# A change to a kernel

A Trainium2 kernel in raw Bass. Each change is traced through the code before it is run; then its result is given, and at the end why.

## The inputs

From the reference program:

~~~python
kernel_name = 'mk_adaln_ffn_d1_seqx_r2_4e4282'
~~~

The reference program's inputs, by name, type and shape:

~~~text
x: float32 [8, 512, 512]
cond_256: float32 [8, 128]
L0_cond_q_right: float32 [4, 128]
L0_cond_spectral_gate: float32 [1, 1, 1, 128]
L0_ffn_gate_w: float32 [8, 512]
L0_ffn_w1: float32 [8, 512, 512]
L0_ffn_w2: float32 [8, 512, 512]
~~~

## The kernel

This version passes the check below.

~~~python
import numpy as np
from contextlib import ExitStack
import concourse.bass as bass
from concourse import mybir
FP32 = mybir.dt.float32
F32R = mybir.dt.float32r
FP16 = mybir.dt.float16
U32 = mybir.dt.uint32
I32 = mybir.dt.int32
ALU = mybir.AluOpType
ACT = mybir.ActivationFunctionType
AX = mybir.AxisListType
P = 128
B, T_SEQ, D = 8, 512, 512
N = B * T_SEQ
NT = N // P
E, F = 8, 512
CAP = N // E
C4 = D // P
F4 = F // P
S4 = CAP // P
LAST = E - 1
TG = 512
NG = N // TG
TPG = TG // P
CHUNKS = ((0, 8), (8, 16), (16, 24), (24, 32))
GW = 32
XRING = 4
KV, KA = 4, 3
KT = KV + KA
ROUNDS = 8
TC = P // E
KEY_MID = 0.5
NR = NT + 1
SPARE = CAP
NEPS = 1e-8
THRESHOLD = 0.9
KEY_ULP = 2.0 ** -24
CF, NCF = {}, 0
for _name, _width in (("ident", P), ("sel", E), ("signA", 16), ("signB", 16), ("slot", S4), ("start", KT), ("need", KT),
                      ("step", ROUNDS * KT), ("offset", ROUNDS * KT)):
    CF[_name] = (NCF, NCF + _width)
    NCF += _width
CH, NCH = {}, 0
for _name, _width in (("iota", CAP), ("ones", P), ("chunks", P), ("lower", P), ("levels", E * E), ("diff", P), ("shift", P),
                      ("nwrap", P), ("wrap", P), ("rowbase", 2)):
    CH[_name] = (NCH, NCH + _width)
    NCH += _width
QA, QB, QG = 13, 29, 45
NQ = QG + E * C4
SA = [[1, -1, -1, -1], [1, 1, -1, 1], [1, 1, 1, -1], [1, -1, 1, 1]]
SB = [[1, 1, 1, 1], [-1, 1, -1, 1], [-1, 1, 1, -1], [-1, -1, 1, 1]]
def build(nc, xt_d, x_d, small_d, w1_d, w2_d, cf_d, ch_d, out_d):
    probs_d = nc.dram_tensor("probs_scratch", (N * E, 1), FP32, kind="Internal").ap()
    ctx = ExitStack()
    with ctx:
        ctx.enter_context(nc.allow_low_precision(reason="counts up to 256 are exact in float16"))
        def sb(name, shape, dt=FP32):
            return ctx.enter_context(nc.sbuf_tensor(name, shape, dt))
        def sem(name):
            return ctx.enter_context(nc.semaphore(name))
        cf = sb("cf", [P, NCF])
        ch = sb("ch", [P, NCH], FP16)
        small = sb("small", [P, NQ])
        cfv = lambda k: cf[:, CF[k][0]:CF[k][1]]
        chv = lambda k: ch[:, CH[k][0]:CH[k][1]]
        sq = sb("sq", [P, 12])
        nrm = sb("nrm", [P, 12])
        facA = sb("facA", [P, 4, 4])
        facB = sb("facB", [P, 4, 4])
        ham = sb("ham", [P, 4, 4, 4])
        rot = sb("rot", [P, 4, 4])
        gprod = sb("gprod", [P, C4, E, C4])
        gfold = sb("gfold", [P, C4, GW])
        region = sb("region", [P, XRING * C4 * TG])
        xt = region[:, :].rearrange("p (r c n) -> p r c n", r=XRING, c=C4)
        lev = sb("lev", [P, NT, E, E], FP16)
        tk = lambda name: sb(name, [P, NT, E])
        cent, prob, rank, csum, arank, key = (tk(n) for n in ("cent", "prob", "rank", "csum", "arank", "key"))
        ulp = csum
        height = cent[:, :, :].bitcast(FP16)[:, :, 0:E]
        rmax = sb("rmax", [P, NT])
        rsum = sb("rsum", [P, NT])
        lowlev = sb("lowlev", [P, E, E])
        rstar = sb("rstar", [P, E])
        keys = sb("keys", [P, N // TC])
        hits = region[:, 0:KT * N // TC // 2].bitcast(FP16).rearrange("p (k n) -> p k n", k=KT)
        base = sb("base", [P, 2, KT])
        thr = sb("thr", [P, 2, KT])
        nxt = sb("nxt", [P, KT])
        cnt = sb("cnt", [P, 2, KT], FP16)
        passed = sb("passed", [P, KT])
        best = sb("best", [P, 1])
        tb = sb("tb", [P, E])
        mask = sb("mask", [P, E, 2, NT], FP16)
        seg = sb("seg", [P, E * 2 * NT], FP16)
        incl = sb("incl", [P, E, 2, NT], FP16)
        rows = sb("rows", [P, E, 2, NR], FP16)
        begin = sb("begin", [P, E, 2])
        after = [sb(f"after{i}", [P, 2, CAP], FP16) for i in range(2)]
        before_slot = sb("before_slot", [P, S4, NT], FP16)
        tabf = sb("tabf", [P, S4])
        tabg = sb("tabg", [P, S4])
        tabx = sb("tabx", [P, S4])
        scat = sb("scat", [P, E, S4], U32)
        gath = sb("gath", [P, E, S4], U32)
        pidx = sb("pidx", [P, E, S4], U32)
        w1raw = sb("w1raw", [P, 2, C4, F])
        w2raw = sb("w2raw", [P, F4, D])
        w1rot = sb("w1rot", [P, C4, F])
        w1h = [sb(f"w1h{i}", [P, C4, F], F32R) for i in range(2)]
        w1l = [sb(f"w1l{i}", [P, C4, F], F32R) for i in range(2)]
        w2h = [sb(f"w2h{i}", [P, F4, D], F32R) for i in range(2)]
        w2l = [sb(f"w2l{i}", [P, F4, D], F32R) for i in range(2)]
        xg = [sb("xg", [P, S4, D])[:, :, :], region[:, 0:S4 * D].rearrange("p (s d) -> p s d", s=S4)]
        xh = sb("xh", [P, C4, CAP], F32R)
        xl = sb("xl", [P, C4, CAP], F32R)
        hf = sb("hf", [P, 2, CAP])
        hh = sb("hh", [P, F4, CAP], F32R)
        hl = sb("hl", [P, F4, CAP], F32R)
        score = sb("score", [P, 2, S4])
        ysb = sb("ysb", [P, S4, D])
        warm = sb("warm", [P, 1])
        before = xg[0][:, 0:2, :].rearrange("p s d -> p (s d)").rearrange("p (t e f) -> p t e f", e=E, f=E)
        mass = xg[0][:, 2:4, :].rearrange("p s d -> p (s d)").rearrange("p (t e f) -> p t e f", e=E, f=E)
        parts = hf[:, :, 0:P]
        diag = ysb[:, :, :].rearrange("p s d -> p (s d)").rearrange("p (q c) -> p q c", c=P)
        bank = [ctx.enter_context(nc.psum_tensor(f"bank{i}", [P, 512], FP32)) for i in range(8)]
        xbank, hbank, ybank = bank[0:2], bank[2:4], bank[4:6]
        vbank = bank[6][:, 0:S4 * NR].rearrange("p (s r) -> p s r", r=NR)
        x0bank = lambda s: bank[(0, 1, 4, 5)[s]][:, :].rearrange("p (c n) -> p c n", c=C4)
        pbank, lbank, rbank = bank[1:3], [bank[i] for i in (0, 3, 5, 7)], bank[4]
        fbank, kbank, cbank, obank, dbank = [bank[i] for i in (6, 0, 3, 5)], bank[7], bank[1:3], bank[3], bank[7]
        HALF = CAP // 2
        halved = lambda a, n: a[:, 2 * (n % 2):2 * (n % 2) + 2, HALF * (n // 2):HALF * (n // 2 + 1)]
        tiled = lambda a, e, n: halved(a, n) if e == 0 else a[:, n, :]
        paired = lambda a, e: a.rearrange("p (f n) -> p f n", f=2) if e == 0 else a
        starts_of = lambda n, e0, e1: (obank[:, 0:2 * (e1 - e0)] if n == 0 else
                                       dbank[:, 512 - 2 * (e1 - e0):512]).rearrange("p (e m) -> p e m", m=2)
        small_in, cf_in, ch_in = sem("small_in"), sem("cf_in"), sem("ch_in")
        xt_in = [sem(f"xt_in{i}") for i in range(XRING)]
        w1_in = [sem(f"w1_in{i}") for i in range(2)]
        w2_in = sem("w2_in")
        out_base, probs_out = sem("out_base"), sem("probs_out")
        squares, roots = sem("squares"), sem("roots")
        rot_ready, diag_ready, fold_mm = sem("rot_ready"), sem("diag_ready"), sem("fold_mm")
        gate_folded, parts_mm, parts_ev, logits_mm = sem("gate_folded"), sem("parts_mm"), sem("parts_ev"), sem("logits_mm")
        dve_step = sem("dve_step")
        centred, exped, prob_ready = sem("centred"), sem("exped"), sem("prob_ready")
        lev_ready, lev_mm = sem("lev_ready"), sem("lev_mm")
        key_ready, key_mm = sem("key_ready"), sem("key_mm")
        thr_ready, cnt_v, cnt_a, cnt_mm = sem("thr_ready"), sem("cnt_v"), sem("cnt_a"), sem("cnt_mm")
        base_ready, tb_mm = sem("base_ready"), sem("tb_mm")
        incl_ready, off_mm, rows_mm, rows_ready, begin_ready = (
            sem(n) for n in ("incl_ready", "off_mm", "rows_mm", "rows_ready", "begin_ready"))
        after_ready, v_mm, gath_ready, slots_ready = (sem(n) for n in ("after_ready", "v_mm", "gath_ready", "slots_ready"))
        xg_in = [[sem(f"xg_in{b}{i}") for i in range(S4)] for b in range(2)]
        score_in = [sem(f"score_in{i}") for i in range(2)]
        xt_mm, x_hi, x_lo = sem("xt_mm"), sem("x_hi"), sem("x_lo")
        w1_term, w1_rot, w1_hi, w1_lo = sem("w1_term"), sem("w1_rot"), sem("w1_hi"), sem("w1_lo")
        w2_hi, w2_lo = sem("w2_hi"), sem("w2_lo")
        h_mm, h_act, h_hi, h_lo = sem("h_mm"), sem("h_act"), sem("h_hi"), sem("h_lo")
        y_mm, y_ev = sem("y_mm"), sem("y_ev")
        added = [sem(f"added{i}") for i in range(S4)]
        block = ctx.enter_context(nc.Block())
        @block.sync
        def _(sp):
            sp.dma_start(small[:, :], small_d).then_inc(small_in, 16)
            def load_x(g):
                if g >= XRING:
                    sp.wait_ge(parts_mm, g - XRING + 1)
                sp.dma_start(xt[:, g % XRING], xt_d[g]).then_inc(xt_in[g % XRING], 16)
            def load_w1(e):
                if e >= 2:
                    sp.wait_ge(w1_rot, C4 * (e - 1))
                sp.dma_start(w1raw[:, e % 2], w1_d[e]).then_inc(w1_in[e % 2], 16)
            def load_w2(e):
                if e >= 1:
                    sp.wait_ge(w2_lo, e)
                if e == 1:
                    sp.wait_ge(xt_mm, S4)
                sp.dma_start(w2raw[:, :, :], w2_d[e]).then_inc(w2_in, 16)
            sp.dma_start(cf[:, :], cf_d).then_inc(cf_in, 16)
            load_x(0)
            load_x(1)
            sp.dma_start(ch[:, :], ch_d).then_inc(ch_in, 16)
            for g in range(2, NG):
                load_x(g)
            load_w1(0)
            load_w1(1)
            load_w2(0)
            sp.dma_start(out_d[0:N, :], x_d).then_inc(out_base, 16)
            sp.dma_start(out_d[N:N + SPARE, :], x_d[0:SPARE, :]).then_inc(out_base, 16)
            sp.wait_ge(prob_ready, len(CHUNKS))
            sp.dma_start(probs_d.rearrange("(p n) o -> p (n o)", p=P),
                         prob[:, :, :].rearrange("p t e -> p (t e)")).then_inc(probs_out, 16)
            for e in range(1, E):
                load_w2(e)
                if e + 1 < E:
                    load_w1(e + 1)
            for s in range(S4):
                sp.wait_ge(added[s], 16 * E)
        @block.gpsimd
        def _(pool):
            def gather_x(e):
                pool.wait_ge(gath_ready, e + 1)
                if e >= 2:
                    pool.wait_ge(xt_mm, C4 * (e - 1))
                for s in range(S4):
                    pool.indirect_dma_start(xg[e % 2][:, s, :], None, x_d,
                                            bass.IndirectOffsetOnAxis(gath[:, e, s:s + 1], 0)).then_inc(xg_in[e % 2][s], 16)
            def gather_scores(e):
                pool.wait_ge(slots_ready, e + 1)
                if e >= 2:
                    pool.wait_ge(y_ev, S4 * (e - 1))
                for s in range(S4):
                    pool.indirect_dma_start(score[:, e % 2, s:s + 1], None, probs_d,
                                            bass.IndirectOffsetOnAxis(pidx[:, e, s:s + 1], 0)).then_inc(score_in[e % 2], 16)
            def scatter(e, s):
                if 1 <= e < LAST and s == 0:
                    for k in range(S4):
                        pool.wait_ge(added[k], 16 * e)
                pool.wait_ge(y_ev, S4 * e + s + 1)
                pool.indirect_dma_start(out_d, bass.IndirectOffsetOnAxis(scat[:, e, s:s + 1], 0), ysb[:, s, :], None,
                                        compute_op=ALU.add if e < LAST else ALU.bypass).then_inc(added[s], 16)
            def gather_sums():
                pool.wait_ge(xt_mm, C4 * LAST)
                for k in range(S4):
                    pool.wait_ge(added[k], 16 * LAST)
                for s in range(S4):
                    pool.indirect_dma_start(xg[E % 2][:, s, :], None, out_d,
                                            bass.IndirectOffsetOnAxis(scat[:, LAST, s:s + 1], 0)).then_inc(xg_in[E % 2][s], 16)
            pool.wait_ge(probs_out, 16)
            gather_x(0)
            gather_x(1)
            gather_scores(0)
            gather_scores(1)
            pool.wait_ge(out_base, 32)
            for e in range(E):
                if e == LAST:
                    gather_sums()
                if e + 2 < E:
                    gather_x(e + 2)
                for s in range(S4):
                    scatter(e, s)
                if e + 2 < E:
                    gather_scores(e + 2)
        @block.scalar
        def _(act):
            act.wait_ge(squares, 1)
            nc.scalar.activation(nrm[:, 4:6], nrm[:, 2:4], ACT.Sqrt).then_inc(roots, 1)
            def w1_first(e, j):
                if j == 0:
                    act.wait_ge(w1_in[e % 2], 16 * (e // 2 + 1))
                    act.wait_ge(w1_lo, C4 * e)
                nc.scalar.activation(w1rot[:, j, :], w1raw[:, e % 2, 0, :], ACT.Copy, scale=rot[:, j, 0:1]).then_inc(w1_term, 1)
            def w1_high(e, j):
                act.wait_ge(w1_rot, C4 * e + j + 1)
                if e >= 2:
                    act.wait_ge(h_mm, F4 * (e - 1))
                nc.scalar.activation(w1h[e % 2][:, j, :], w1rot[:, j, :], ACT.Copy).then_inc(w1_hi, 1)
            def w2_high(e):
                act.wait_ge(w2_in, 16 * (e + 1))
                if e >= 2:
                    act.wait_ge(y_mm, S4 * (e - 1))
                nc.scalar.activation(w2h[e % 2][:, :, :], w2raw[:, :, :], ACT.Copy).then_inc(w2_hi, 1)
            def x_high(e, j):
                act.wait_ge(xt_mm, C4 * e + j + 1)
                nc.scalar.activation(xh[:, j, :], xbank[j % 2][:, :], ACT.Copy).then_inc(x_hi, 1)
            def x_high0(s):
                act.wait_ge(xt_mm, s + 1)
                nc.scalar.activation(xh[:, :, s * P:(s + 1) * P], x0bank(s), ACT.Copy).then_inc(x_hi, 1)
            def hidden(e, f):
                n = F4 * e + f
                act.wait_ge(h_mm, n + 1)
                if n >= 2:
                    act.wait_ge(h_lo, n - 1)
                nc.scalar.activation(hf[:, n % 2, :], hbank[n % 2][:, :], ACT.Gelu).then_inc(h_act, 1)
                act.wait_ge(h_act, n + 1)
                if e >= 1:
                    act.wait_ge(y_mm, S4 * e)
                nc.scalar.activation(tiled(hh, e, f), paired(hf[:, n % 2, :], e), ACT.Copy).then_inc(h_hi, 1)
            def y_out(e, s):
                n = S4 * e + s
                act.wait_ge(y_mm, n + 1)
                if s == 0:
                    act.wait_ge(score_in[e % 2], 16 * S4 * (e // 2 + 1))
                if e >= 1:
                    act.wait_ge(added[s], 16 * e)
                nc.scalar.activation(ysb[:, s, :], ybank[n % 2][:, :], ACT.Copy,
                                     scale=score[:, e % 2, s:s + 1]).then_inc(y_ev, 1)
            act.wait_ge(cf_in, 16)
            nc.scalar.activation(warm[:, :], cfv("ident")[:, 0:1], ACT.Exp)
            def diagonal(j):
                if j == 0:
                    act.wait_ge(rot_ready, 1)
                for i in range(C4):
                    last = nc.scalar.activation(diag[:, j * C4 + i, :], cfv("ident"), ACT.Copy, scale=rot[:, j, i:i + 1])
                last.then_inc(diag_ready, 1)
            def part_out(g):
                act.wait_ge(parts_mm, g + 1)
                if g >= 2:
                    act.wait_ge(logits_mm, g - 1)
                nc.scalar.activation(parts[:, g % 2, :], pbank[g % 2][:, 0:P], ACT.Copy).then_inc(parts_ev, 1)
            def exp(c):
                lo, hi = CHUNKS[c]
                act.wait_ge(centred, c + 1)
                nc.scalar.activation(cent[:, lo:hi], cent[:, lo:hi], ACT.Exp).then_inc(exped, 1)
            def w1_folded(j):
                act.wait_ge(fold_mm, j + 1)
                nc.scalar.activation(w1rot[:, j, :], fbank[j][:, :], ACT.Copy).then_inc(w1_rot, 1)
            def rows_out(n, e0, e1):
                act.wait_ge(rows_mm, n + 1)
                w = e1 - e0
                nc.scalar.activation(rows[:, e0:e1, :, 0:NT],
                                     dbank[:, 0:2 * w * NT].rearrange("p (e m t) -> p e m t", m=2, t=NT),
                                     ACT.Copy).then_inc(rows_ready, 1)
                if n == 1:
                    nc.scalar.activation(begin[:, e0:e1], starts_of(n, e0, e1), ACT.Copy).then_inc(begin_ready, 1)
            g = 0
            for c, (_, hi) in enumerate(CHUNKS):
                while g < hi // TPG:
                    if g < C4:
                        diagonal(g)
                    part_out(g)
                    g += 1
                exp(c)
            w1_folded(0)
            w1_high(0, 0)
            for r in range(ROUNDS):
                act.wait_ge(thr_ready, r + 1)
                if r >= 2:
                    act.wait_ge(cnt_mm, r - 1)
                for k in range(KV, KT):
                    last = nc.scalar.activation(hits[:, k, :], keys[:, :], ACT.Sign, bias=thr[:, r % 2, k:k + 1],
                                                accum_out=cnt[:, r % 2, k:k + 1])
                last.then_inc(cnt_a, 1)
                if r == 1:
                    w1_folded(1)
                    w1_high(0, 1)
                if r == ROUNDS // 2 + 1:
                    w1_folded(2)
                    w1_high(0, 2)
            w1_folded(3)
            w1_high(0, 3)
            rows_out(0, 0, 2)
            w2_high(0)
            nc.scalar.activation(warm[:, :], cfv("ident")[:, 0:1], ACT.Gelu)
            x_high0(0)
            x_high0(1)
            rows_out(1, 2, E)
            x_high0(2)
            w1_first(1, 0)
            for e in range(E):
                more = e + 1 < E
                hidden(e, 0)
                if e == 0:
                    x_high0(3)
                if more:
                    w1_first(e + 1, 1)
                hidden(e, 1)
                if more:
                    w1_high(e + 1, 0)
                hidden(e, 2)
                if more:
                    w1_high(e + 1, 1)
                    w1_first(e + 1, 2)
                hidden(e, 3)
                if more:
                    x_high(e + 1, 0)
                    x_high(e + 1, 1)
                    w1_first(e + 1, 3)
                    w1_high(e + 1, 2)
                    y_out(e, 0)
                    x_high(e + 1, 2)
                    x_high(e + 1, 3)
                    w1_high(e + 1, 3)
                    y_out(e, 1)
                    w2_high(e + 1)
                    y_out(e, 2)
                    if e + 2 < E:
                        w1_first(e + 2, 0)
                    y_out(e, 3)
        @block.vector
        def _(dve):
            steps = [0]
            def then(ins):
                steps[0] += 1
                ins.then_inc(dve_step, 1)
                dve.wait_ge(dve_step, steps[0])
            def rotate_w1(e, j):
                dst = w1rot[:, j, :]
                dve.wait_ge(w1_term, C4 * (e - 1) + j + 1)
                for i in range(1, C4):
                    ins = nc.vector.scalar_tensor_tensor(dst, w1raw[:, e % 2, i, :], rot[:, j, i:i + 1], dst,
                                                         ALU.mult, ALU.add)
                    if i < C4 - 1:
                        then(ins)
                ins.then_inc(w1_rot, 1)
            def w1_low(e, j0, j1):
                dve.wait_ge(w1_hi, C4 * e + j1)
                nc.vector.tensor_tensor(w1l[e % 2][:, j0:j1, :], w1rot[:, j0:j1, :], w1h[e % 2][:, j0:j1, :].bitcast(FP32),
                                        ALU.subtract).then_inc(w1_lo, j1 - j0)
            def w2_low(e):
                dve.wait_ge(w2_hi, e + 1)
                nc.vector.tensor_tensor(w2l[e % 2][:, :, :], w2raw[:, :, :], w2h[e % 2][:, :, :].bitcast(FP32),
                                        ALU.subtract).then_inc(w2_lo, 1)
            def x_low(e, j):
                dve.wait_ge(x_hi, C4 * e + j + 1)
                nc.vector.tensor_tensor(xl[:, j, :], xbank[j % 2][:, :], xh[:, j, :].bitcast(FP32),
                                        ALU.subtract).then_inc(x_lo, 1)
            def x_low0(s):
                dve.wait_ge(x_hi, s + 1)
                nc.vector.tensor_tensor(xl[:, :, s * P:(s + 1) * P], x0bank(s), xh[:, :, s * P:(s + 1) * P].bitcast(FP32),
                                        ALU.subtract).then_inc(x_lo, 1)
            def h_low(e, f):
                n = F4 * e + f
                dve.wait_ge(h_hi, n + 1)
                nc.vector.tensor_tensor(tiled(hl, e, f), paired(hf[:, n % 2, :], e), tiled(hh, e, f).bitcast(FP32),
                                        ALU.subtract).then_inc(h_lo, 1)
            def slots_after(e):
                if e < 2:
                    dve.wait_ge(off_mm, 1)
                    first = starts_of(0, 0, 2)[:, e]
                else:
                    dve.wait_ge(begin_ready, 1)
                    dve.wait_ge(v_mm, e - 1)
                    first = begin[:, e]
                for m in range(2):
                    last = nc.vector.tensor_scalar(after[e % 2][:, m, :], chv("iota"), first[:, m:m + 1], None, ALU.is_ge)
                last.then_inc(after_ready, 1)
            def slot_tables(e):
                dve.wait_ge(v_mm, e + 1)
                then(nc.vector.tensor_tensor(before_slot[:, :, :], vbank[:, :, 0:NT],
                                             cfv("slot").unsqueeze(2).to_broadcast([P, S4, NT]), ALU.is_le))
                then(nc.vector.tensor_reduce(tabg[:, :], before_slot[:, :, :], AX.X, ALU.add))
                then(nc.vector.tensor_tensor(tabf[:, :], tabg[:, :], vbank[:, :, NT], ALU.add))
                nc.vector.tensor_scalar(gath[:, e, :], tabf[:, :], float(N - 1), None, ALU.min).then_inc(gath_ready, 1)
                then(nc.vector.tensor_scalar(tabg[:, :], tabf[:, :], float(N - 1), None, ALU.min))
                nc.vector.tensor_scalar(pidx[:, e, :], tabg[:, :], float(E), float(e), ALU.mult, ALU.add)
                then(nc.vector.scalar_tensor_tensor(tabx[:, :], tabf[:, :], float(N), cfv("slot"), ALU.is_ge, ALU.mult))
                nc.vector.tensor_tensor(scat[:, e, :], tabf[:, :], tabx[:, :], ALU.add).then_inc(slots_ready, 1)
            def count_tokens(e0, e1):
                w = e1 - e0
                flat = lambda x: x[:, e0:e1].rearrange("p e m t -> p (e m t)")
                for m, op in enumerate((ALU.is_gt, ALU.is_equal)):
                    ins = nc.vector.tensor_tensor(mask[:, e0:e1, m, :], key[:, :, e0:e1].rearrange("p t e -> p e t"),
                                                  tb[:, e0:e1].unsqueeze(2).to_broadcast([P, w, NT]), op)
                then(ins)
                nc.vector.tensor_tensor_scan(flat(incl), seg[:, 0:w * 2 * NT], flat(mask), 0.0, ALU.mult,
                                             ALU.add).then_inc(incl_ready, 1)
            nc.vector.memset(gfold[:, :, :], 0.0)
            dve.wait_ge(small_in, 16)
            then(nc.vector.tensor_tensor(sq[:, :], small[:, 0:12], small[:, 0:12], ALU.mult))
            nc.vector.tensor_reduce(nrm[:, 0:1], sq[:, 0:8], AX.X, ALU.add)
            then(nc.vector.tensor_reduce(nrm[:, 1:2], sq[:, 8:12], AX.X, ALU.add))
            nc.vector.tensor_scalar(nrm[:, 2:4], nrm[:, 0:2], NEPS, None, ALU.add).then_inc(squares, 1)
            dve.wait_ge(cf_in, 16)
            nc.vector.tensor_tensor(facA[:, :, :].rearrange("p i k -> p (i k)"), small[:, QA:QB], cfv("signA"), ALU.mult)
            then(nc.vector.tensor_tensor(facB[:, :, :].rearrange("p j k -> p (j k)"), small[:, QB:QG], cfv("signB"), ALU.mult))
            then(nc.vector.tensor_tensor(ham[:, :, :, :], facA[:, :, :].unsqueeze(1).to_broadcast([P, 4, 4, 4]),
                                         facB[:, :, :].unsqueeze(2).to_broadcast([P, 4, 4, 4]), ALU.mult))
            nc.vector.tensor_reduce(rot[:, :, :], ham[:, :, :, :], AX.X, ALU.add)
            dve.wait_ge(roots, 1)
            then(nc.vector.reciprocal(nrm[:, 6:8], nrm[:, 4:6]))
            then(nc.vector.tensor_tensor(nrm[:, 6:8], nrm[:, 6:8], nrm[:, 2:4], ALU.mult))
            then(nc.vector.tensor_tensor(nrm[:, 6:8], nrm[:, 6:8], nrm[:, 4:6], ALU.add))
            then(nc.vector.tensor_tensor(nrm[:, 8:9], nrm[:, 6:7], nrm[:, 7:8], ALU.mult))
            then(nc.vector.reciprocal(nrm[:, 9:10], nrm[:, 8:9]))
            then(nc.vector.tensor_scalar(nrm[:, 10:11], nrm[:, 9:10], small[:, 12:13], 4.0, ALU.mult, ALU.mult))
            nc.vector.tensor_scalar(rot[:, :, :], rot[:, :, :], nrm[:, 10:11], None, ALU.mult).then_inc(rot_ready, 1)
            dve.wait_ge(rot_ready, 1)
            gw = small[:, QG:NQ].rearrange("p (e c) -> p e c", c=C4)
            then(nc.vector.tensor_tensor(gprod[:, :, :, :], rot[:, :, :].unsqueeze(2).to_broadcast([P, C4, E, C4]),
                                         gw.unsqueeze(1).to_broadcast([P, C4, E, C4]), ALU.mult))
            nc.vector.tensor_reduce(gfold[:, :, 0:E], gprod[:, :, :, :], AX.X, ALU.add).then_inc(gate_folded, 1)
            nc.vector.memset(seg[:, :], 1.0)
            then(nc.vector.memset(before, 0.0))
            nc.vector.memset(seg[:, :].rearrange("p (g t) -> p g t", t=NT)[:, :, 0:1], 0.0)
            def route(c):
                lo, hi = CHUNKS[c]
                w = hi - lo
                sl = slice(lo, hi)
                logits = lbank[c][:, 0:w * GW].rearrange("p (t x) -> p t x", x=GW)[:, :, 0:E]
                bef, mas = before[:, 0:w], mass[:, 0:w]
                wide = lambda a: a.unsqueeze(2).to_broadcast([P, w, E])
                dve.wait_ge(logits_mm, hi // TPG)
                then(nc.vector.tensor_reduce(rmax[:, sl], logits, AX.X, ALU.max))
                nc.vector.tensor_tensor(cent[:, sl], logits, wide(rmax[:, sl]), ALU.subtract).then_inc(centred, 1)
                dve.wait_ge(exped, c + 1)
                then(nc.vector.tensor_reduce(rsum[:, sl], cent[:, sl], AX.X, ALU.add))
                then(nc.vector.reciprocal(rsum[:, sl], rsum[:, sl]))
                nc.vector.tensor_tensor(prob[:, sl], cent[:, sl], wide(rsum[:, sl]), ALU.mult).then_inc(prob_ready, 1)
                dve.wait_ge(prob_ready, c + 1)
                for e in range(E):
                    for f0, f1, op in ((0, e, ALU.is_ge), (e + 1, E, ALU.is_gt)):
                        if f0 < f1:
                            last = nc.vector.tensor_tensor(bef[:, :, e, f0:f1], prob[:, sl, f0:f1],
                                                           prob[:, sl, e:e + 1].to_broadcast([P, w, f1 - f0]), op)
                then(last)
                nc.vector.tensor_reduce(rank[:, sl], bef, AX.X, ALU.add)
                then(nc.vector.tensor_tensor(mas, bef, prob[:, sl].unsqueeze(2).to_broadcast([P, w, E, E]), ALU.mult))
                nc.vector.tensor_reduce(csum[:, sl], mas, AX.X, ALU.add)
                then(nc.vector.tensor_scalar(arank[:, sl], rank[:, sl], -1.0, float(E + 1), ALU.mult, ALU.add))
                nc.vector.scalar_tensor_tensor(height[:, sl], csum[:, sl], THRESHOLD, arank[:, sl], ALU.is_lt, ALU.mult)
                then(nc.vector.scalar_tensor_tensor(key[:, sl], rank[:, sl], 1.0, prob[:, sl], ALU.add, ALU.subtract))
                if c == 0:
                    dve.wait_ge(ch_in, 16)
                nc.vector.tensor_tensor(lev[:, sl], height[:, sl].unsqueeze(2).to_broadcast([P, w, E, E]),
                                        chv("levels").rearrange("p (r e) -> p r e", e=E).unsqueeze(1).to_broadcast([P, w, E, E]),
                                        ALU.is_ge).then_inc(lev_ready, 1)
                nc.vector.tensor_scalar(ulp[:, sl], rank[:, sl], 0.0, KEY_ULP, ALU.is_equal, ALU.mult)
                then(nc.vector.scalar_tensor_tensor(key[:, sl], rank[:, sl], 1.0, key[:, sl], ALU.add, ALU.subtract))
                nc.vector.scalar_tensor_tensor(key[:, sl], key[:, sl], KEY_MID, ulp[:, sl], ALU.subtract, ALU.subtract)
            for c in range(len(CHUNKS)):
                route(c)
            dve.wait_ge(lev_mm, 1)
            then(nc.vector.tensor_scalar(lowlev[:, :, :], rbank[:, 0:E * E].rearrange("p (r e) -> p e r", e=E),
                                         float(CAP), None, ALU.is_lt))
            then(nc.vector.tensor_reduce(rstar[:, :], lowlev[:, :, :], AX.X, ALU.add))
            then(nc.vector.scalar_tensor_tensor(arank[:, :, :], rstar[:, :].unsqueeze(1).to_broadcast([P, NT, E]), float(E + 1),
                                                height[:, :, :], ALU.subtract, ALU.add))
            then(nc.vector.scalar_tensor_tensor(key[:, :, :], arank[:, :, :], 4.0, key[:, :, :], ALU.mult, ALU.add))
            nc.vector.tensor_scalar(key[:, :, :], key[:, :, :], 2.0, -1.0, ALU.min, ALU.max).then_inc(key_ready, 1)
            table = lambda k, r: cfv(k)[:, r * KT:(r + 1) * KT]
            nc.vector.tensor_copy(base[:, 0, :], cfv("start"))
            w1_low(0, 0, 1)
            dve.wait_ge(key_mm, 1)
            nc.vector.tensor_copy(keys[:, :], kbank[:, 0:N // TC])
            nc.vector.tensor_tensor(thr[:, 0, :], cfv("start"), table("offset", 0), ALU.add).then_inc(thr_ready, 1)
            dve.wait_ge(thr_ready, 1)
            for r in range(ROUNDS):
                now, new = r % 2, (r + 1) % 2
                if r >= 2:
                    dve.wait_ge(cnt_mm, r - 1)
                for k in range(KV):
                    last = nc.vector.tensor_scalar(hits[:, k, :], keys[:, :], thr[:, now, k:k + 1], None, ALU.is_ge, ALU.add,
                                                   accum_out=cnt[:, now, k:k + 1])
                last.then_inc(cnt_v, 1)
                if r >= 1:
                    then(nc.vector.scalar_tensor_tensor(base[:, now, :], table("step", r - 1), best[:, :], base[:, new, :],
                                                        ALU.mult, ALU.add))
                if r + 1 < ROUNDS:
                    nc.vector.tensor_tensor(nxt[:, :], base[:, now, :], table("offset", r + 1), ALU.add)
                dve.wait_ge(cnt_mm, r + 1)
                then(nc.vector.scalar_tensor_tensor(passed[:, :], cbank[now][:, 0:KT], 0.0, cfv("need"), ALU.add,
                                                    ALU.is_ge, accum_out=best[:, :]))
                if r + 1 < ROUNDS:
                    nc.vector.scalar_tensor_tensor(thr[:, new, :], table("step", r), best[:, :], nxt[:, :], ALU.mult,
                                                   ALU.add).then_inc(thr_ready, 1)
                    dve.wait_ge(thr_ready, r + 2)
                else:
                    nc.vector.scalar_tensor_tensor(base[:, new, :], table("step", r), best[:, :], base[:, now, :],
                                                   ALU.mult, ALU.add).then_inc(base_ready, 1)
            w1_low(0, 1, 2)
            dve.wait_ge(tb_mm, 1)
            then(nc.vector.tensor_copy(tb[:, :], kbank[:, 0:E]))
            count_tokens(0, 2)
            nc.vector.tensor_copy(rows[:, :, :, NT], chv("rowbase").unsqueeze(1).to_broadcast([P, E, 2])).then_inc(rows_ready, 1)
            slots_after(0)
            w1_low(0, 2, 3)
            slot_tables(0)
            slots_after(1)
            w1_low(0, 3, C4)
            slot_tables(1)
            count_tokens(2, E)
            x_low0(0)
            x_low0(1)
            x_low0(2)
            slots_after(2)
            w2_low(0)
            for e in range(E):
                more, later = e + 1 < E, e + 2 < E
                if e >= 1:
                    w2_low(e)
                if e >= 1 and more:
                    rotate_w1(e + 1, 0)
                if e >= 1 and later:
                    slots_after(e + 2)
                h_low(e, 0)
                if e == 0:
                    x_low0(3)
                    slot_tables(2)
                    rotate_w1(1, 0)
                elif more:
                    rotate_w1(e + 1, 1)
                h_low(e, 1)
                if e == 0:
                    rotate_w1(1, 1)
                elif later:
                    slot_tables(e + 2)
                h_low(e, 2)
                if more:
                    rotate_w1(e + 1, 2)
                h_low(e, 3)
                if more:
                    x_low(e + 1, 0)
                    x_low(e + 1, 1)
                if more:
                    rotate_w1(e + 1, 3)
                    x_low(e + 1, 2)
                    x_low(e + 1, 3)
                if more:
                    w1_low(e + 1, 0, C4)
            def y_sum(s):
                n = S4 * LAST + s
                dve.wait_ge(y_mm, n + 1)
                if s == 0:
                    dve.wait_ge(score_in[LAST % 2], 16 * S4 * (LAST // 2 + 1))
                dve.wait_ge(added[s], 16 * LAST)
                dve.wait_ge(xg_in[E % 2][s], 16 * (E // 2 + 1))
                nc.vector.scalar_tensor_tensor(ysb[:, s, :], ybank[n % 2][:, :], score[:, LAST % 2, s:s + 1], xg[E % 2][:, s, :],
                                               ALU.mult, ALU.add).then_inc(y_ev, 1)
            for s in range(S4):
                y_sum(s)
        @block.tensor
        def _(pe):
            ident = cfv("ident")
            def slot_rows(e):
                pe.wait_ge(after_ready, e + 1)
                pe.wait_ge(rows_ready, 2 if e < 2 else 3)
                if e >= 1:
                    pe.wait_ge(slots_ready, e)
                for s in range(S4):
                    for m in range(2):
                        last = nc.tensor.matmul(vbank[:, s, :], after[e % 2][:, m, s * P:(s + 1) * P], rows[:, e, m, :],
                                                start=(m == 0), stop=(m == 1))
                last.then_inc(v_mm, 1)
            def transpose_x(e, chunks):
                for s in range(S4):
                    pe.wait_ge(xg_in[e % 2][s], 16 * (e // 2 + 1))
                for j in chunks:
                    if e >= 1 and C4 * e + j >= C4 + 2:
                        pe.wait_ge(x_lo, C4 * e + j - 1)
                    elif e == 1:
                        pe.wait_ge(x_lo, C4)
                    for s in range(S4):
                        last = nc.tensor.transpose(xbank[j % 2][:, s * P:(s + 1) * P], xg[e % 2][:, s, j * P:(j + 1) * P], ident)
                    last.then_inc(xt_mm, 1)
            def transpose_x0(s):
                pe.wait_ge(xg_in[0][s], 16)
                for j in range(C4):
                    last = nc.tensor.transpose(x0bank(s)[:, j, :], xg[0][:, s, j * P:(j + 1) * P], ident)
                last.then_inc(xt_mm, 1)
            def keep_clock(n):
                for _ in range(n):
                    nc.tensor.matmul(cbank[1][:, :], chv("ones"), ch[:, 0:512], start=True, stop=True)
            def split_product(dst, ah, al, bh, bl, first, last):
                nc.tensor.matmul(dst, ah, bh, start=first, stop=False)
                nc.tensor.matmul(dst, ah, bl, start=False, stop=False)
                return nc.tensor.matmul(dst, al, bh, start=False, stop=last)
            def layer1(e, f):
                if f == 0:
                    pe.wait_ge(w1_lo, C4 * (e + 1))
                n = F4 * e + f
                if n >= 2:
                    pe.wait_ge(h_act, n - 1)
                fs = slice(f * P, (f + 1) * P)
                for j in range(C4):
                    if f == 0 and e >= 1:
                        pe.wait_ge(x_lo, C4 * e + j + 1)
                    last = split_product(hbank[n % 2][:, :], w1h[e % 2][:, j, fs], w1l[e % 2][:, j, fs],
                                         xh[:, j, :], xl[:, j, :], j == 0, j == C4 - 1)
                last.then_inc(h_mm, 1)
            def layer1_half(n):
                if n == 0:
                    pe.wait_ge(w1_lo, C4)
                    pe.wait_ge(x_lo, S4 // 2)
                if n == 2:
                    pe.wait_ge(x_lo, S4)
                if n >= 2:
                    pe.wait_ge(h_act, n - 1)
                ns = slice(HALF * (n // 2), HALF * (n // 2 + 1))
                for i in range(2):
                    f = 2 * (n % 2) + i
                    fs = slice(f * P, (f + 1) * P)
                    for j in range(C4):
                        last = split_product(hbank[n % 2][:, i * HALF:(i + 1) * HALF], w1h[0][:, j, fs], w1l[0][:, j, fs],
                                             xh[:, j, ns], xl[:, j, ns], j == 0, j == C4 - 1)
                last.then_inc(h_mm, 1)
            def layer2(e, s):
                if s == 0:
                    pe.wait_ge(w2_lo, e + 1)
                n = S4 * e + s
                if n >= 2:
                    pe.wait_ge(y_ev, n - 1)
                ss = slice(s * P, (s + 1) * P)
                for f in range(F4):
                    if e == 0:
                        if f == 0:
                            pe.wait_ge(h_lo, 2 if s < 2 else F4)
                    elif s == 0:
                        pe.wait_ge(h_lo, F4 * e + f + 1)
                    last = split_product(ybank[n % 2][:, :], hh[:, f, ss], hl[:, f, ss],
                                         w2h[e % 2][:, f, :], w2l[e % 2][:, f, :], f == 0, f == F4 - 1)
                last.then_inc(y_mm, 1)
            def gate(g):
                pe.wait_ge(xt_in[g % XRING], 16 * (g // XRING + 1))
                if g >= 2:
                    pe.wait_ge(parts_ev, g - 1)
                for j in range(C4):
                    for u in range(TPG):
                        last = nc.tensor.matmul(pbank[g % 2][u * GW:(u + 1) * GW, 0:P], gfold[:, j, :],
                                                xt[:, g % XRING, j, u * P:(u + 1) * P], start=(j == 0), stop=(j == C4 - 1))
                last.then_inc(parts_mm, 1)
            def logits_by_token(g):
                pe.wait_ge(parts_ev, g + 1)
                c = next(c for c, (lo, hi) in enumerate(CHUNKS) if lo <= g * TPG < hi)
                at = g * TPG * GW - CHUNKS[c][0] * GW
                nc.tensor.transpose(lbank[c][:, at:at + P], parts[:, g % 2, :], ident).then_inc(logits_mm, 1)
            def count_ranks(c):
                pe.wait_ge(lev_ready, c + 1)
                for t in range(*CHUNKS[c]):
                    last = nc.tensor.matmul(rbank[:, 0:E * E], chv("ones"), lev[:, t].rearrange("p r e -> p (r e)"),
                                            start=(t == 0), stop=(t == NT - 1))
                if c == len(CHUNKS) - 1:
                    last.then_inc(lev_mm, 1)
            def fold(j, i):
                term = nc.tensor.matmul(fbank[j][:, :], diag[:, j * C4 + i, :], w1raw[:, 0, i, :],
                                        start=(i == 0), stop=(i == C4 - 1))
                if i == C4 - 1:
                    term.then_inc(fold_mm, 1)
            pe.wait_ge(gate_folded, 1)
            for g in range(NG):
                gate(g)
                if g == 0:
                    pe.wait_ge(cf_in, 16)
                logits_by_token(g)
            pe.wait_ge(ch_in, 16)
            count_ranks(0)
            count_ranks(1)
            pe.wait_ge(diag_ready, C4)
            pe.wait_ge(w1_in[0], 16)
            for i in range(C4):
                fold(0, i)
            count_ranks(2)
            count_ranks(3)
            fold(1, 0)
            fold(1, 1)
            pe.wait_ge(centred, len(CHUNKS))
            pe.wait_ge(cf_in, 16)
            pe.wait_ge(key_ready, 1)
            for c in range(NT // TC):
                last = nc.tensor.transpose(kbank[:, c * P:(c + 1) * P],
                                           key[:, c * TC:(c + 1) * TC, :].rearrange("p t e -> p (t e)"), ident)
            last.then_inc(key_mm, 1)
            fold(1, 2)
            fold(1, 3)
            for r in range(ROUNDS):
                fold(2 + r // C4, r % C4)
                pe.wait_ge(cnt_v, r + 1)
                pe.wait_ge(cnt_a, r + 1)
                nc.tensor.matmul(cbank[r % 2][:, 0:KT], chv("chunks"), cnt[:, r % 2, :],
                                 start=True, stop=True).then_inc(cnt_mm, 1)
            pe.wait_ge(base_ready, 1)
            nc.tensor.matmul(kbank[:, 0:E], base[:, ROUNDS % 2, 0:1].to_broadcast([P, P]), cfv("sel"),
                             start=True, stop=True).then_inc(tb_mm, 1)
            def count_before(n, e0, e1):
                pe.wait_ge(incl_ready, n + 1)
                w = e1 - e0
                starts_out = starts_of(n, e0, e1)
                ends = incl[:, e0:e1, :, NT - 1]
                nc.tensor.matmul(starts_out, chv("lower"), ends, start=True, stop=False)
                nc.tensor.matmul(starts_out[:, :, 1], chv("ones"), ends[:, :, 0], start=False, stop=True).then_inc(off_mm, 1)
                steps_out = dbank[:, 0:2 * w * NT].rearrange("p (e m t) -> p e m t", m=2, t=NT)
                ends = incl[:, e0:e1, :, NT - 1:NT].to_broadcast([P, w, 2, NT])
                nc.tensor.matmul(steps_out, chv("diff"), incl[:, e0:e1], start=True, stop=False)
                nc.tensor.matmul(steps_out, chv("shift"), ends, start=False, stop=False)
                nc.tensor.matmul(steps_out[:, :, 1, :], chv("nwrap"), incl[:, e0:e1, 0, :], start=False, stop=False)
                nc.tensor.matmul(steps_out[:, :, 1, :], chv("wrap"), ends[:, :, 0, :],
                                 start=False, stop=True).then_inc(rows_mm, 1)
            pe.wait_ge(w1_rot, C4)
            count_before(0, 0, 2)
            slot_rows(0)
            keep_clock(4)
            slot_rows(1)
            keep_clock(3)
            transpose_x0(0)
            keep_clock(2)
            transpose_x0(1)
            count_before(1, 2, E)
            transpose_x0(2)
            for e in range(E):
                if e == 0:
                    layer1_half(0)
                    transpose_x0(3)
                    slot_rows(2)
                    layer1_half(1)
                    layer1_half(2)
                    layer1_half(3)
                else:
                    layer1(e, 0)
                    layer1(e, 1)
                    if e + 2 < E:
                        slot_rows(e + 2)
                    layer1(e, 2)
                    layer1(e, 3)
                if e + 1 < E:
                    transpose_x(e + 1, (0, 1))
                layer2(e, 0)
                if e + 1 < E:
                    transpose_x(e + 1, (2, 3))
                for s in range(1, S4):
                    layer2(e, s)
def shape_constants():
    p = np.arange(P)
    cf = np.zeros((P, NCF), np.float32)
    ch = np.zeros((P, NCH), np.float16)
    cf[:, slice(*CF["ident"])] = np.eye(P)
    cf[:, slice(*CF["sel"])] = p[:, None] == np.arange(E)[None]
    cf[:, slice(*CF["signA"])] = np.ravel(SA)[None]
    cf[:, slice(*CF["signB"])] = np.ravel(np.transpose(SB))[None]
    k = np.arange(KT)
    act = k >= KV
    sign = np.where(act, -1.0, 1.0)
    cf[:, slice(*CF["start"])] = -KEY_MID * sign
    cf[:, slice(*CF["need"])] = np.where(act, 2.0 * CAP - N, CAP)
    for r in range(ROUNDS):
        step = float(KT + 1) ** -(r + 1)
        cf[:, CF["step"][0] + r * KT:CF["step"][0] + (r + 1) * KT] = sign * step
        cf[:, CF["offset"][0] + r * KT:CF["offset"][0] + (r + 1) * KT] = sign * ((k + 1) * step - act * KEY_ULP / 2)
    cf[:, slice(*CF["slot"])] = p[:, None] + np.arange(S4)[None] * P
    ch[:, slice(*CH["iota"])] = np.arange(CAP)[None]
    above = p[:, None] == p[None] - 1
    corner = (p[:, None] == P - 1) & (p[None] == 0)
    ch[:, slice(*CH["diff"])] = np.eye(P) - above
    ch[:, slice(*CH["shift"])] = above
    ch[:, slice(*CH["nwrap"])] = -1.0 * corner
    ch[:, slice(*CH["wrap"])] = corner
    ch[:, CH["rowbase"][0]] = NT * (p > 0)
    ch[:, CH["rowbase"][0] + 1] = np.where(p > 0, NT, -NT * (P - 1))
    ch[:, slice(*CH["ones"])] = 1
    ch[:, slice(*CH["chunks"])] = p[:, None] % E == p[None] % E
    ch[:, slice(*CH["lower"])] = p[:, None] < p[None]
    ch[:, slice(*CH["levels"])] = np.repeat(E + 2 - np.arange(1, E + 1), E)[None]
    return cf, ch
def kernel(x, cond_256, L0_cond_q_right, L0_cond_spectral_gate, L0_ffn_gate_w, L0_ffn_w1, L0_ffn_w2):
    import concourse.bacc as bacc
    from concourse.bass_utils import run_bass_kernel_spmd
    rows = np.ascontiguousarray(np.asarray(x).reshape(N, D))
    xt = np.ascontiguousarray(rows.reshape(P, NG, TPG, C4, P).transpose(1, 4, 3, 2, 0)).reshape(NG, P, C4, TG)
    cond, right = np.asarray(cond_256).T, np.asarray(L0_cond_q_right).T
    xor = np.arange(4)[:, None] ^ np.arange(4)[None]
    gw = np.asarray(L0_ffn_gate_w).reshape(E, C4, P).transpose(2, 0, 1).reshape(P, E * C4)
    small = np.ascontiguousarray(np.concatenate(
        [cond, right, np.asarray(L0_cond_spectral_gate).reshape(P, 1), cond[:, xor.ravel()], right[:, xor.ravel()], gw], axis=1))
    w1 = np.ascontiguousarray(np.asarray(L0_ffn_w1).reshape(E, F, C4, P).transpose(0, 3, 2, 1))
    w2 = np.ascontiguousarray(np.asarray(L0_ffn_w2).reshape(E, D, F4, P).transpose(0, 3, 2, 1))
    cf, ch = shape_constants()
    nc = bacc.Bacc("TRN2", target_bir_lowering=False, num_devices=1)
    arrays, aps = {}, []
    for name, a in (("xt", xt), ("x", rows), ("small", small), ("w1", w1), ("w2", w2), ("cf", cf), ("ch", ch)):
        arrays[f"in_{name}"] = a
        aps.append(nc.dram_tensor(f"in_{name}", a.shape, mybir.dt.from_np(a.dtype), kind="ExternalInput").ap())
    out = nc.dram_tensor("out", (N + SPARE, D), FP32, kind="ExternalOutput").ap()
    build(nc, *aps, out)
    r = run_bass_kernel_spmd(nc, [arrays], core_ids=[0])
    return np.asarray(r.results[0]["out"])[0:N].reshape(B, T_SEQ, D)
~~~

## The check

Each version is built for the chip and then run in the instruction-level simulator with its race detector on. The run must end, and the outputs must be finite and agree with the reference within bounds. A version can fail by a data race, a semaphore race, a deadlock, NaN or inf, wrong values, a read of memory that it has not written, or a refusal by the build. The simulator fills memory that was never written with NaN and refuses most reads of bytes that still belong to an earlier tile.

## Change 1, to the kernel above

~~~diff
--- before.py
+++ after.py
@@ -173,13 +173,20 @@
             def load_w1(e):
                 if e >= 2:
                     sp.wait_ge(w1_rot, C4 * (e - 1))
-                sp.dma_start(w1raw[:, e % 2], w1_d[e]).then_inc(w1_in[e % 2], 16)
+                landed = 16 * C4 * (e // 2)
+                for i in range(C4):
+                    if e >= 2 and i >= 2:
+                        sp.wait_ge(w1_in[e % 2], landed + 16 * (i - 1))
+                    sp.dma_start(w1raw[:, e % 2, i, :], w1_d[e][:, i, :]).then_inc(w1_in[e % 2], 16)
             def load_w2(e):
                 if e >= 1:
                     sp.wait_ge(w2_lo, e)
                 if e == 1:
                     sp.wait_ge(xt_mm, S4)
-                sp.dma_start(w2raw[:, :, :], w2_d[e]).then_inc(w2_in, 16)
+                for f in range(F4):
+                    if e >= 1 and f >= 2:
+                        sp.wait_ge(w2_in, 16 * (F4 * e + f - 1))
+                    sp.dma_start(w2raw[:, f, :], w2_d[e][:, f, :]).then_inc(w2_in, 16)
             sp.dma_start(cf[:, :], cf_d).then_inc(cf_in, 16)
             load_x(0)
             load_x(1)
@@ -251,7 +258,7 @@
             nc.scalar.activation(nrm[:, 4:6], nrm[:, 2:4], ACT.Sqrt).then_inc(roots, 1)
             def w1_first(e, j):
                 if j == 0:
-                    act.wait_ge(w1_in[e % 2], 16 * (e // 2 + 1))
+                    act.wait_ge(w1_in[e % 2], 16 * C4 * (e // 2 + 1))
                     act.wait_ge(w1_lo, C4 * e)
                 nc.scalar.activation(w1rot[:, j, :], w1raw[:, e % 2, 0, :], ACT.Copy, scale=rot[:, j, 0:1]).then_inc(w1_term, 1)
             def w1_high(e, j):
@@ -260,7 +267,7 @@
                     act.wait_ge(h_mm, F4 * (e - 1))
                 nc.scalar.activation(w1h[e % 2][:, j, :], w1rot[:, j, :], ACT.Copy).then_inc(w1_hi, 1)
             def w2_high(e):
-                act.wait_ge(w2_in, 16 * (e + 1))
+                act.wait_ge(w2_in, 16 * F4 * (e + 1))
                 if e >= 2:
                     act.wait_ge(y_mm, S4 * (e - 1))
                 nc.scalar.activation(w2h[e % 2][:, :, :], w2raw[:, :, :], ACT.Copy).then_inc(w2_hi, 1)
@@ -730,7 +737,7 @@
             count_ranks(0)
             count_ranks(1)
             pe.wait_ge(diag_ready, C4)
-            pe.wait_ge(w1_in[0], 16)
+            pe.wait_ge(w1_in[0], 16 * C4)
             for i in range(C4):
                 fold(0, i)
             count_ranks(2)
~~~

### Trace

1. Hunks in order.
 - Hunk 1, `load_w1`: one DMA into `w1raw[:, e % 2]` becomes four, into `w1raw[:, e % 2, i, :]`, each adding 16 to `w1_in[e % 2]`. For `e >= 2` and `i >= 2` there is a wait on `w1_in[e % 2]` at `landed + 16 * (i - 1)`.
 - Hunk 1, `load_w2`: one DMA becomes four, into `w2raw[:, f, :]`, each adding 16 to `w2_in`. For `e >= 1` and `f >= 2` there is a wait at `16 * (F4 * e + f - 1)`.
 - Hunk 2, `w1_first`: the ScalarE wait becomes `16 * C4 * (e // 2 + 1)`.
 - Hunk 3, `w2_high`: the wait becomes `16 * F4 * (e + 1)`.
 - Hunk 4, TensorE before `fold(0, i)`: the wait becomes `16 * C4`.

2. Shapes. `w1` is built as (E, P, C4, F), so `w1_d[e][:, i, :]` is [128, 512] with rows of 2 KiB. The target `w1raw[:, e % 2, i, :]` is [128, 512] FP32. `w2_d[e][:, f, :]` and `w2raw[:, f, :]` are also [128, 512]. Partitions come from dim 0 on both SBUF sides. With i = 0..3 and f = 0..3 every byte of the old transfers is covered once. No allocation changes. Shapes and coverage close.

3. Consumer totals for w1. `load_w1(0)` brings `w1_in[0]` to 64, and TensorE waits for 64. `load_w1(1)` brings `w1_in[1]` to 64, and `w1_first(1, 0)` waits for 16*4*1 = 64. `load_w1(2)` brings `w1_in[0]` to 128, and `w1_first(2, 0)` waits for 16*4*2 = 128. For e = 7, `w1_in[1]` collects loads 1, 3, 5, 7, giving 256, and the wait is 16*4*4 = 256. Can a later load's increments fill an earlier total? `load_w1(4)` first waits for `w1_rot` at 12, which needs the rotations of expert 2, and these follow `w1_term` from `w1_first(2, j)`, behind the wait at 128. `load_w1(2)` waits for `w1_rot` at 4, which needs `w1_folded(3)` and so TensorE folds past their own wait at 64. These waits are for full totals, so every contributing DMA has landed.

4. Consumer totals for w2. `w2_high(0)` waits for 64, `w2_high(1)` for 128, `w2_high(7)` for 512 = 16*4*8. `load_w2(e)` for e >= 1 begins with `sp.wait_ge(w2_lo, e)`, which follows `w2_hi` at e and the earlier total. The previous expert's four DMAs have therefore landed, and the reads of `w2raw` by both engines are finished. The data of `w2raw` is safe.

5. Overwriting `w1raw`. All four slice DMAs of `load_w1(e)` follow `sp.wait_ge(w1_rot, C4 * (e - 1))` in the same queue, so no slice is issued before the old tile is consumed. For e >= 3, `rotate_w1` waits for `w1_term` (the ScalarE read of slice 0), reads slices 1..3 and its last increment follows them; for `load_w1(2)` the count comes from `w1_folded`, behind the TensorE folds; so the buffer reuse closes on that line.

6. Can the new SP waits hang? For `load_w2(1)`, f = 2 waits for 16*(4+2-1) = 80, with 64 landed and two DMAs issued that will add up to 96. f = 3 waits for 96, with three issued that reach 112. For `load_w1(2)`, `landed` = 16*4*1 = 64, i = 2 waits for 80 and i = 3 waits for 96; the issued ones reach 96 and 112. For `load_w1(7)`, `landed` = 16*4*3 = 192 and the waits are 208 and 224. All are reachable from DMAs already issued, so no hang.

7. Which increments meet those waits? Take `load_w2(1)`, the first traced by SP with them. At the start `w2_in` is 64 exactly (step 4). SP issues f = 0 and f = 1 with nothing between them: both are in flight, both add to `w2_in`. Then `sp.wait_ge(w2_in, 80)` runs before f = 2. Is 80 tied to f = 0? That would need f = 0 to complete before f = 1 contributes. The Trainium skill's DMA page states that completion is not FIFO per issuing engine, that each transfer's increments are posted by up to 16 engines that finish independently, and that with two DMAs in flight on one semaphore the wait can pass before the earlier has fully landed. So 80 can be met by f = 0 alone, f = 1 alone, or a mixture such as 9 from one and 7 from the other.

8. Next trip, f = 3: f = 0, 1 and 2 may all be in flight, possible total 112, wait for 96. Any two of the three, or a mixture, meets it. The same holds for `load_w1(2)`: `w1_in[0]` is 64, i = 0 and i = 1 are in flight, and the wait for 80 is not tied to one of them. It repeats for e = 3..7 and for `load_w2(2)` to `load_w2(7)`.

9. Does anything else order f = 0 against f = 1? Between the two `dma_start` calls SP runs no wait, because the guard is `f >= 2`. They share a queue, but issue order on a queue is not completion order. No other engine touches `w2_in` before `w2_high(1)`, which waits for 128. The ambiguity stands.

10. Does this damage data? The waits only pace SP: f = 2 writes `w2raw[:, 2, :]`, disjoint from slices 0 and 1, and consumers wait for full totals (steps 3 and 4). So neither wrong values nor a memory race follows. What remains is a semaphore fault: a partial-count wait that different increments can meet.

11. Comparison with the other semaphores fed by several DMAs. `out_base` gets two and is waited at 32, the total. `score_in` gets four and is waited at multiples of 64, the total. `xg_in` and `added` are separate per s, and `xt_in` per ring slot, so each is waited with one transfer outstanding. The initial loads `load_w1(0)`, `load_w1(1)` and `load_w2(0)` skip the new waits through their guards and are waited in full. Only the new waits use an intermediate value with several DMAs outstanding.

12. Weighing. Shapes, totals, buffer reuse and progress all close. The new pacing waits in `load_w2` (80 and 96 for e = 1) and in `load_w1` (80 and 96 for e = 2) rest on a shared semaphore with two or three unordered DMAs in flight. The ambiguity is built into the program on every schedule, and SP meets it first in `load_w2(1)` at f = 2. The data would be right, so the forecast is a report from the race detector on the semaphore. The remaining doubt is whether the detector lets through a wait that guards no data.

Verdict before the run: it fails with a semaphore race (chance of passing: 9 in 100).

### Result

The version failed with a semaphore race.

~~~text
SemaphoreRace: SP (I-88) waits for semaphore $109 w2_in >= 80, which can be met by SP (I-85) (incremented it to 80) and also by SP (I-86) (incremented it to 96): on hardware the wait may pass after either.
~~~

## Trying a fix

Step 7 found it: `w2_in >= 80` (I-88) is the f = 2 guard of `load_w2(1)`, while I-85 and I-86 are its f = 0 and f = 1 transfers, reaching 80 and 96. Step 8 covers the same slip in `load_w1`. Each parity of slice needs its own semaphore.

~~~diff
--- before.py
+++ after.py
@@ -140,6 +140,6 @@
         small_in, cf_in, ch_in = sem("small_in"), sem("cf_in"), sem("ch_in")
         xt_in = [sem(f"xt_in{i}") for i in range(XRING)]
-        w1_in = [sem(f"w1_in{i}") for i in range(2)]
-        w2_in = sem("w2_in")
+        w1_in = [[sem(f"w1_in{b}{i}") for i in range(2)] for b in range(2)]
+        w2_in = [sem(f"w2_in{i}") for i in range(2)]
         out_base, probs_out = sem("out_base"), sem("probs_out")
         squares, roots = sem("squares"), sem("roots")
@@ -174,9 +174,9 @@
                 if e >= 2:
                     sp.wait_ge(w1_rot, C4 * (e - 1))
-                landed = 16 * C4 * (e // 2)
+                landed = 16 * (C4 // 2) * (e // 2)
                 for i in range(C4):
                     if e >= 2 and i >= 2:
-                        sp.wait_ge(w1_in[e % 2], landed + 16 * (i - 1))
-                    sp.dma_start(w1raw[:, e % 2, i, :], w1_d[e][:, i, :]).then_inc(w1_in[e % 2], 16)
+                        sp.wait_ge(w1_in[e % 2][i % 2], landed + 16 * (i // 2))
+                    sp.dma_start(w1raw[:, e % 2, i, :], w1_d[e][:, i, :]).then_inc(w1_in[e % 2][i % 2], 16)
             def load_w2(e):
                 if e >= 1:
@@ -186,6 +186,6 @@
                 for f in range(F4):
                     if e >= 1 and f >= 2:
-                        sp.wait_ge(w2_in, 16 * (F4 * e + f - 1))
-                    sp.dma_start(w2raw[:, f, :], w2_d[e][:, f, :]).then_inc(w2_in, 16)
+                        sp.wait_ge(w2_in[f % 2], 16 * ((F4 // 2) * e + f // 2))
+                    sp.dma_start(w2raw[:, f, :], w2_d[e][:, f, :]).then_inc(w2_in[f % 2], 16)
             sp.dma_start(cf[:, :], cf_d).then_inc(cf_in, 16)
             load_x(0)
@@ -259,5 +259,6 @@
             def w1_first(e, j):
                 if j == 0:
-                    act.wait_ge(w1_in[e % 2], 16 * C4 * (e // 2 + 1))
+                    for i in range(2):
+                        act.wait_ge(w1_in[e % 2][i], 16 * (C4 // 2) * (e // 2 + 1))
                     act.wait_ge(w1_lo, C4 * e)
                 nc.scalar.activation(w1rot[:, j, :], w1raw[:, e % 2, 0, :], ACT.Copy, scale=rot[:, j, 0:1]).then_inc(w1_term, 1)
@@ -268,5 +269,6 @@
                 nc.scalar.activation(w1h[e % 2][:, j, :], w1rot[:, j, :], ACT.Copy).then_inc(w1_hi, 1)
             def w2_high(e):
-                act.wait_ge(w2_in, 16 * F4 * (e + 1))
+                for i in range(2):
+                    act.wait_ge(w2_in[i], 16 * (F4 // 2) * (e + 1))
                 if e >= 2:
                     act.wait_ge(y_mm, S4 * (e - 1))
@@ -738,5 +740,6 @@
             count_ranks(1)
             pe.wait_ge(diag_ready, C4)
-            pe.wait_ge(w1_in[0], 16 * C4)
+            for i in range(2):
+                pe.wait_ge(w1_in[0][i], 16 * (C4 // 2))
             for i in range(C4):
                 fold(0, i)
~~~

Each paced wait now counts one outstanding transfer: `load_w2(1)` waits for 48 on a semaphore that stood at 32 and received only slice f - 2. Slice f is issued after that wait. Consumers wait for both totals, 32 per load, and the next load stays behind `w2_lo` or `w1_rot`. The patch adds three semaphores and several counts to get right; no wait needs an unissued transfer. A different fault hidden by the first remains possible but unlikely. Chance of passing: 93 in 100.

The patched version passed the check.

The pass confirms the split with the consumer counts of 32 per load. It was not run on a chip. No run tested the `load_w1` lines alone. The patch cures the fault and keeps the eight slice transfers; it gives up a little freedom, as f = 3 now waits for f = 1 even where f = 2 lands first. "Each parity of slice needs its own semaphore" is too strong: by the code, waiting before every slice for all the slices issued before it would also do (not run).

## Why change 1 failed

What decides is that an intermediate count names a transfer only if no other transfer in flight can fill it. The simulator's message applies that rule, and the Trainium skill's DMA page gives its ground: completion is not FIFO per issuing engine. Before the change each load was one DMA, and `w2_lo` or `w1_rot` held back the next one on the same semaphore, so no wait could be filled by two candidates.

On a chip the early pass would only weaken the pacing. Slices are disjoint, `w2_lo` and `w1_rot` guard reuse before the first slice, and consumers wait for full totals such as 128. By the code no data would be harmed (not run).

The trace in hindsight. The forecast of the trace was right, and step 7 decided it. Step 9 has one false phrase: "No other engine touches `w2_in` before `w2_high(1)`". `w2_high(0)` on ScalarE waits for it at 64 before that; it adds nothing and orders nothing between f = 0 and f = 1, so the conclusion holds. The result settles the doubt of step 12: the detector does object to a wait that guards no data. The message did not reach the second site, `w1_in[0]` at 80 in `load_w1(2)`; in the patched version its waits too have a semaphore per slice parity.

To carry over. When one DMA is split into several on a shared semaphore, check each intermediate-count wait: every increment that it does not count must be ordered after the wait or after the increments that it counts. Pieces in flight together have no such order, and this matters even if the wait merely paces the queue.
